# A change to a kernel

A Trainium2 kernel in raw Bass. Each change is traced through the code before it is run; then its result is given, and at the end why.

## The inputs

From the reference program:

~~~python
kernel_name = 'mk_sandwich_d1_jaxref_r4_9a8496'
~~~

The reference program's inputs, by name, type and shape:

~~~text
L0_attn_u: float32 [2, 2048, 256]
L0_attn_in_proj_w: float32 [1024, 256]
L0_attn_out_proj_w: float32 [256, 512]
L0_attn_fwd_conv_w: float32 [512, 1, 4]
L0_attn_fwd_conv_b: float32 [512]
L0_attn_fwd_x_proj_w: float32 [96, 512]
L0_attn_fwd_dt_w: float32 [512, 64]
L0_attn_fwd_dt_b: float32 [512]
L0_attn_fwd_A_log: float32 [512, 16]
L0_attn_fwd_D: float32 [512]
L0_attn_bwd_conv_w: float32 [512, 1, 4]
L0_attn_bwd_conv_b: float32 [512]
L0_attn_bwd_x_proj_w: float32 [96, 512]
L0_attn_bwd_dt_w: float32 [512, 64]
L0_attn_bwd_dt_b: float32 [512]
L0_attn_bwd_A_log: float32 [512, 16]
L0_attn_bwd_D: float32 [512]
L0_ffn_ln1_g: float32 [256]
L0_ffn_ln1_b: float32 [256]
L0_ffn_Wqkv: float32 [256, 768]
L0_ffn_Wproj: float32 [256, 256]
L0_ffn_ln2_g: float32 [256]
L0_ffn_ln2_b: float32 [256]
L0_ffn_Wgate: float32 [256, 8]
L0_ffn_W1: float32 [8, 256, 1024]
L0_ffn_b1: float32 [8, 1024]
L0_ffn_W2: float32 [8, 1024, 256]
L0_ffn_b2: float32 [8, 256]
~~~

## The kernel

This version passes the check below. Parts that the changes do not touch are left out, as marked.

~~~python
from contextlib import ExitStack
import concourse.bass as bass
from concourse import mybir
ACT = mybir.ActivationFunctionType
ALU = mybir.AluOpType
AX_X = mybir.AxisListType.X
F32 = mybir.dt.float32
BF16 = mybir.dt.bfloat16
I32 = mybir.dt.int32
U32 = mybir.dt.uint32
P = 128
B, L, D = 2, 2048, 256
NTOK = B * L
# ... lines 14 to 22 left out
KD = D // P
H, HD = 16, 16
# ... lines 25 to 27 left out
STACK = 6 * HD
# ... lines 29 to 92 left out
def tok_view(ap):
    return ap.rearrange("(b c j p) d -> b c p j d", b=B, c=NC, p=P)
def project_inputs(nc, k, u, in_wT, xin, sz):
    with Stage(nc, "proj") as s:
# ... lines 97 to 106 left out
        turn = [s.ps(f"turn{i}", [P, C]) for i in range(KD)]
# ... lines 108 to 119 left out
        def _(sp):
            sp.dma_start(w[:, :, :], in_wT.rearrange("(k p) m -> p k m", p=P)).then_inc(loaded_w, 16)
            sp.wait_ge(zeroed, 1)
            for b in range(B):
                sp.dma_start(xinv[b, :, :, 0:HALO], zeros[:, :, :]).then_inc(pads, 16)
                sp.dma_start(xinv[b, :, :, HALO + L:], zeros[:, :, :]).then_inc(pads, 16)
            with sp.Fori(0, B) as b:
# ... lines 127 to 133 left out
            sp.wait_ge(pads, 16 * 2 * B)
            for i in range(2):
                sp.wait_ge(stored_x[i], 16 * (B * NC // 2 + 1))
                sp.wait_ge(stored_z[i], 16 * (B * NC // 2 + 1))
        @block.gpsimd
        def _(pool):
            pool.memset(zeros[:, :, :], 0.0).then_inc(zeroed, 1)
            with pool.Fori(0, B) as b:
# ... lines 142 to 147 left out
        def _(dve):
# ... lines 149 to 152 left out
            with dve.Fori(0, B) as b:
                for c in range(NC):
# ... lines 155 to 172 left out
                    dve.tensor_copy(hT[:, 1, :], turn[1][:, :]).then_inc(h_dve, 1)
# ... lines 174 to 178 left out
        def _(act):
# ... lines 180 to 182 left out
            with act.Fori(0, B) as b:
                for c in range(NC):
# ... lines 185 to 191 left out
                    act.activation(hT[:, 0, :], turn[0][:, :], ACT.Copy).then_inc(h_act, 1)
# ... lines 193 to 197 left out
        def _(pe):
            pe.sem_inc(turned, 2)
            pe.wait_ge(loaded_w, 16)
            with pe.Fori(0, B) as b:
                for c in range(NC):
                    t = b * NC + c
                    pe.wait_ge(xn_done, t + 3)
                    for q in range(KD):
                        for j in range(JT):
                            last = pe.transpose(turn[q][:, j * P:(j + 1) * P], xn[:, j, q * P:(q + 1) * P],
# ... lines 208 to 222 left out
def scan_channels(nc, k, xin, y, convw, convb, xpw_dt, xpw_bc, dtw, dtb, alog, dskip):
    with Stage(nc, "scan") as s:
# ... lines 225 to 270 left out
        UNITS = B * NC * 2
        def all_units(eng, body):
            with eng.Fori(0, B) as b:
# ... lines 274 to 277 left out
        def _(sp):
# ... lines 279 to 282 left out
            def load(b, c, d, f):
                sp.wait_ge(conv_out, f * DT)
                hold(sp, k)
                at = c * C if d == 0 else (NC - 1 - c) * C + HALO
                sp.dma_start(xw[d][:, :, :], xinv[b][:, :, bass.ds(at, C + HALO)]).then_inc(loaded_x[d], 16)
            all_units(sp, load)
# ... lines 289 to 292 left out
        def _(pool):
# ... lines 294 to 301 left out
            with pool.Fori(0, B) as b:
# ... lines 303 to 428 left out
        def _(dve):
# ... lines 430 to 478 left out
            def scan(d, s0, n):
# ... lines 480 to 483 left out
                r = slice(None) if d == 0 else slice(None, None, -1)
# ... lines 485 to 624 left out
def mix_and_qkv(nc, k, y, sz, u, out_wT, g1, b1, wqkv, rope, x1, xf, qk, va):
    with Stage(nc, "mix") as s:
# ... lines 627 to 643 left out
        rc = [s.sb(f"rc{i}", [P, 2, 2, H, HD // 2]) for i in range(2)]
        rs = [s.sb(f"rs{i}", [P, 2, 2, H, HD // 2]) for i in range(2)]
        rot = [s.sb(f"rot{i}", [P, 2, H, HD]) for i in range(2)]
        rest = [s.sb(f"rest{i}", [P, 2, H, HD]) for i in range(2)]
        parts = s.sb("parts", [P, JT, 2, H, 6, HD], BF16)
        vt = [s.sb(f"vt{i}", [P, JT, H, HD + 1]) for i in range(2)]
        heads = [s.sb(f"heads{i}", [STACK, 4, 2, C], BF16) for i in range(H // 4)]
        turn = [s.ps(f"turn{i}", [P, C]) for i in range(2)]
        po = s.ps("po", [P, JT, D])
        pqk = s.ps("pqk", [P, 2, 2, H, HD // 2])
# ... lines 654 to 657 left out
        stored_h = s.sems(*[f"stored_h{i}" for i in range(H // 4)])
# ... lines 659 to 670 left out
        LAST = B * NC - 1
        def chunks(eng, body):
            with eng.Fori(0, B) as b:
# ... lines 674 to 676 left out
        def _(sp):
# ... lines 678 to 682 left out
            def load(b, c, t):
                i = t % 2 if isinstance(t, int) else c % 2
                sp.wait_ge(x1_read, t + 1)
                sp.wait_ge(gated_ok, t + 1)
                sp.dma_start(yf[i][:, :, :], y[b * (2 * NC) + (2 * c + 1)]).then_inc(loaded[i], 16)
                sp.dma_start(yb[i][:, :, :], y[b * (2 * NC) + (2 * (NC - 1 - c) + 2)]).then_inc(loaded[i], 16)
                sp.dma_start(z[i][:, :, :], szv[b, c]).then_inc(loaded[i], 16)
                sp.dma_start(ut[i][:, :, :], uv[b, c]).then_inc(loaded[i], 16)
            chunks(sp, load)
            load(0, 0, LAST + 1)
            load(0, 0, LAST + 2)
        @block.gpsimd
        def _(pool):
# ... lines 696 to 712 left out
            def chunk(b, c, t):
# ... lines 714 to 731 left out
                pool.dma_start(vav[b, c].rearrange("p j (h e) -> p j h e", h=H), vt[i][:, :, :, :]
# ... lines 733 to 735 left out
            pool.wait_ge(stored_x1, 16 * B * NC)
            pool.wait_ge(stored_xf, 16 * B * NC)
            for i in range(2):
                pool.wait_ge(stored_v[i], 16 * B * HB)
        @block.vector
        def _(dve):
# ... lines 742 to 795 left out
            def chunk(b, c, t):
                i, nth = c % 2, b * HB + c // 2
                for j in range(JT):
# ... lines 799 to 801 left out
                    for dst, which in ((co, 0), (si, 1)):
                        last = dve.tensor_tensor(
                            dst[:, :, :, :, :].rearrange("p w f h e -> p w (f h) e"),
                            pqk[:, :, :, :, :].rearrange("p w f h e -> p w (f h) e"),
                            tab[:, which, c, j, :, :].unsqueeze(2).broadcast_to([P, 2, 2 * H, HD // 2]), ALU.mult)
# ... lines 807 to 813 left out
                    dve.wait_ge(hd_turned, t * H)
# ... lines 815 to 825 left out
        def _(act):
# ... lines 827 to 829 left out
            def store_heads(b, c, t, g):
                act.wait_ge(hd_out, t * H + 4 * g + 5)
                for w in range(2):
                    act.dma_start(qk[b, 4 * g:4 * g + 4, w, :, c * C:c * C + C].rearrange("h r l -> r h l"),
                                  heads[g][:, :, w, :]).then_inc(stored_h[g], 16)
            act.preload_act_table_set(EXP_AND_LN)
            def gated_copy(n, m):
                act.wait_ge(g_turned, n * DT + m + 1)
                act.wait_ge(o_mm, n)
                act.activation(gT[:, m, :], turn[m % 2][:, :], ACT.Copy).then_inc(g_out, 1)
# ... lines 840 to 844 left out
            def h_copies(n):
                act.wait_ge(v_mm, n * JT)
                for m in range(KD):
                    act.wait_ge(h_turned, n * KD + m + 1)
                    act.activation(hT[:, m, :], turn[m % 2][:, :], ACT.Copy).then_inc(h_out, 1)
# ... lines 850 to 863 left out
            def chunk(b, c, t):
                i, nth = c % 2, b * HB + c // 2
                for j in range(JT):
# ... lines 867 to 870 left out
                    act.activation(vt[i][:, j, :, 0:HD], pv[:, :].rearrange("p (h e) -> p h e", h=H), ACT.Copy
# ... lines 872 to 878 left out
                for h in range(H):
                    g = h // 4
                    act.wait_ge(hd_turned, t * H + h + 1)
# ... lines 882 to 888 left out
                store_heads(b, c, t, H // 4 - 1)
                h_copies(t + 1)
            chunks(act, chunk)
            for g in range(H // 4):
                act.wait_ge(stored_h[g], 32 * B * NC)
        @block.tensor
        def _(pe):
            pe.wait_ge(loaded_w, 16 * NW)
            def turn_gated(n, m):
                if m == 0:
                    pe.wait_ge(gated_ok, n + 3)
                    pe.wait_ge(h_out, n * KD)
                if m >= 2:
                    pe.wait_ge(g_out, n * DT + m - 1)
                for j in range(JT):
                    last = pe.transpose(turn[m % 2][:, j * P:(j + 1) * P], gated[:, j, m * P:(m + 1) * P],
                                        k["ident"][:, :])
                last.then_inc(g_turned, 1)
            def out_project(n):
                pe.wait_ge(g_out, n * DT + DT)
                pe.wait_ge(n_ok, n * 3)
                for j in range(JT):
                    for m in range(DT):
                        last = pe.matmul(po[:, j, :], gT[:, m, j * P:(j + 1) * P], wo[:, m, :], start=m == 0,
                                         stop=m == DT - 1)
                last.then_inc(o_mm, 1)
            def turn_h(n):
                pe.wait_ge(h_ok, n * 2 + 2)
                pe.wait_ge(g_out, n * DT + DT)
                for m in range(KD):
                    for j in range(JT):
                        last = pe.transpose(turn[m % 2][:, j * P:(j + 1) * P], ht[:, j, m * P:(m + 1) * P],
                                            k["ident"][:, :])
                    last.then_inc(h_turned, 1)
            for m in range(DT):
                turn_gated(0, m)
            out_project(0)
            turn_h(0)
            def chunk(b, c, t):
                pe.wait_ge(h_out, t * KD + KD)
                for j in range(JT):
                    q = t * JT + j
                    pe.wait_ge(rc_ok, q)
                    for m in range(KD):
                        last = pe.matmul(pqk[:, :, :, :, :].rearrange("p w f h e -> p (w f h e)"),
                                         hT[:, m, j * P:(j + 1) * P], wq[:, m, 0:2 * D], start=m == 0, stop=m == 1)
                    last.then_inc(qk_mm, 1)
                    pe.wait_ge(v_out, q)
                    for m in range(KD):
                        last = pe.matmul(pv[:, :], hT[:, m, j * P:(j + 1) * P], wq[:, m, 2 * D:], start=m == 0,
                                         stop=m == 1)
                    last.then_inc(v_mm, 1)
                    if j < 2:
                        turn_gated(t + 1, 2 * j)
                        turn_gated(t + 1, 2 * j + 1)
                    if j == JT - 1:
                        out_project(t + 1)
                pe.wait_ge(spread, t * JT + JT)
                pe.wait_ge(lo_ok, t * JT + JT + 1)
                for h in range(H):
                    pe.wait_ge(hd_out, t * H + h)
                    for w in range(2):
                        for j in range(JT):
                            last = pe.transpose(ph[h % 2][:, w, j * P:(j + 1) * P],
                                                parts[:, j, w, h, :, :].rearrange("p a e -> p (a e)"),
                                                k["identb"][:, :])
                    last.then_inc(hd_turned, 1)
                turn_h(t + 1)
            chunks(pe, chunk)
def rope_tables():
    import numpy as np
    inv = (1.0 / np.float32(10000.0) ** (np.arange(0, HD, 2, dtype=np.float32) / np.float32(HD))).astype(np.float32)
    ang = np.arange(L, dtype=np.float32)[:, None] * inv
    t = np.stack([np.cos(ang), np.sin(ang)]).astype(np.float32)
    t = np.stack([t * np.float32(HD ** -0.5), t], 2)
    return np.ascontiguousarray(t.reshape(2, NC, JT, P, 2, HD // 2).transpose(0, 3, 1, 2, 4, 5))
def qkv_layout(w):
    import numpy as np
    w = np.asarray(w).reshape(D, H, 3, 2, HD // 2)
    qk = w[:, :, 0:2].transpose(0, 2, 3, 1, 4).reshape(D, 2 * D)
    return np.ascontiguousarray(np.concatenate([qk, w[:, :, 2].reshape(D, D)], 1))
def attend(nc, k, qk, va, pick_heads, attnT):
    KT = L // P
    QUAD = C // P
    WIDE = 2 * C
    second = [(qc, quad, half) for qc in range(NC) for quad in range(qc + 1) for half in range(2)]
    N2 = len(second)
    ends = [max(i for i, x in enumerate(second) if x[0] == qc) for qc in range(NC)]
# ... lines 977 to 983 stand in the diff
    assert sum(len(f) for f in first) == N1
    SPLIT_AT = max(st for st in range(N2) if first[st])
    TURN_AT = SPLIT_AT + 1
    PLACE_AT = TURN_AT + 1
    ROWS = STACK + 3
    SETS = 4
    with Stage(nc, "attend") as s:
        qt = [s.sb(f"qt{i}", [ROWS, L], BF16) for i in range(SETS)]
        kt_ = [s.sb(f"kt{i}", [ROWS, L], BF16) for i in range(SETS)]
        vall = s.sb("vall", [P, B * KT, H * (HD + 1)])
        vs = [s.sb(f"vs{i}", [P, KT, 32]) for i in range(2)]
        full = [s.sb(f"full{i}", [P, QUAD, C]) for i in range(2)]
        diag = [s.sb(f"diag{i}", [P, QUAD, C]) for i in range(2)]
        pick = s.sb("pick", [P, 2, 64])
        mx = s.sb("mx", [P, KT, JT])
        m = s.sb("m", [P, KT])
        mr = s.sb("mr", [P, KT])
        mparts = s.sb("mparts", [P, 3, KT], BF16)
        mrows = s.sb("mrows", [3 * KT, P], BF16)
        sums = [s.sb(f"sums{i}", [P, NC, C]) for i in range(2)]
        lden = s.sb("lden", [32, C])
        rden = s.sb("rden", [32, C])
        out = s.sb("out", [32, NC, C])
        s1 = [s.ps(f"s1_{i}", [P, C]) for i in range(2)]
        s2 = [s.ps(f"s2_{i}", [P, 2, C]) for i in range(2)]
        pv = s.ps("pv", [P, C])
        px = s.ps("px", [P, C])
        pm = s1[0][0:3 * KT, 0:P // 2].bitcast(BF16)
        loaded = s.sems(*[f"loaded{i}" for i in range(SETS)])
        (loaded_v, loaded_pick, mx_ok, ones_ok, filled, v_ok, s1_mm, s1_read, m_ok, hi_ok, mr_ok, mid_ok, lo_ok, m_turned,
         m_rows, m_in, s2_mm, s2_read, pv_ok, pv_out, added, lden_ok, rden_ok, out_ok) = s.sems(
            "loaded_v", "loaded_pick", "mx_ok", "ones_ok", "filled", "v_ok", "s1_mm", "s1_read", "m_ok", "hi_ok", "mr_ok",
            "mid_ok", "lo_ok", "m_turned", "m_rows", "m_in", "s2_mm", "s2_read", "pv_ok",
            "pv_out", "added", "lden_ok", "rden_ok", "out_ok")
        (stored,) = s.pool_dma_sems("stored")
        vav = va.rearrange("(t p) e -> p t e", p=P)
        NQ = N2 // 2
        quad_no = [i // 2 for i in range(N2)]
        def prob_buffer(st):
            qc, quad, _ = second[st]
            if quad == qc:
                return diag[qc % 2]
            return full[(qc * (qc - 1) // 2 + quad) % 2]
        def quads_back(st):
            own = prob_buffer(st)
            back = 1
            while prob_buffer((st - 2 * back) % N2) is not own:
                back += 1
            return back
        block = s.block()
        def heads(eng, body):
            with eng.Fori(0, B) as b:
                with eng.Fori(0, H // SETS) as turn:
                    for j in range(SETS):
                        hp = turn * (SETS // 2) + j // 2
                        body(b, hp, j % 2, b * H + turn * SETS + j, b * (H // 2) + hp, j, b * (H // SETS) + turn)
        @block.sync
        def _(sp):
            sp.dma_start(pick[:, :, :], pick_heads).then_inc(loaded_pick, 16)
            sp.dma_start(vall[:, :, :], vav).then_inc(loaded_v, 16)
            def load(src, j, n):
                sp.wait_ge(s2_mm, n * N2)
                sp.dma_start(qt[j][0:STACK, :], src[0]).then_inc(loaded[j], 16)
                sp.dma_start(kt_[j][0:STACK, :], src[1]).then_inc(loaded[j], 16)
# ... lines 1048 to 1054 stand in the diff
                pool.memset(kt_[j][STACK:ROWS, :], 1.0).then_inc(ones_ok, 1)
                pool.wait_ge(ones_ok, j + 1)
            for i in range(2):
                pool.memset(diag[i][:, :, :], 0.0).then_inc(filled, 1)
                pool.memset(vs[i][:, :, :], 0.0).then_inc(filled, 1)
            def head(b, hp, i, n, nth, j, turn):
                if i == 1:
                    pool.wait_ge(out_ok, (nth + 1) * NC)
                    hold(pool, k)
                    pool.dma_start(attnT[b, bass.ds(hp * 32, 32), :].rearrange("r (c l) -> r c l", c=NC),
                                   out[:, :, :]).then_inc(stored, 16)
            heads(pool, head)
            pool.wait_ge(stored, 16 * B * H // 2)
        @block.vector
        def _(dve):
            dve.memset(mx[:, :, :], -3.0e38).then_inc(mx_ok, 1)
            dve.sem_inc(s1_read, 2)
            dve.wait_ge(loaded_v, 16)
            dve.wait_ge(filled, 4)
            dve.wait_ge(mx_ok, 1)
            def maxima(n1, st):
                for j, (t, c) in enumerate(first[st]):
                    v = before1[st] + j
                    w = min(C, (t + 1) * P - c * C)
                    dve.wait_ge(s1_mm, n1 * N1 + v + 1)
                    if v == 0:
                        dve.wait_ge(m_ok, n1)
                    dve.tensor_reduce(mx[:, t, c:c + 1], s1[v % 2][:, 0:w], AX_X, ALU.max).then_inc(s1_read, 1)
            def split_max(n1):
                dve.wait_ge(s1_read, (n1 + 1) * N1 + 2)
                dve.wait_ge(lo_ok, n1)
                dve.tensor_reduce(m[:, :], mx[:, :, :], AX_X, ALU.max).then_inc(m_ok, 1)
                dve.wait_ge(m_ok, n1 + 1)
                dve.wait_ge(m_turned, n1)
                dve.tensor_scalar(mparts[:, 0, :], m[:, :], -1.0, None, ALU.mult).then_inc(hi_ok, 1)
                dve.wait_ge(hi_ok, n1 + 1)
                dve.scalar_tensor_tensor(out=mr[:, :], in0=m[:, :], scalar=-1.0, in1=mparts[:, 0, :], op0=ALU.mult,
                                         op1=ALU.subtract).then_inc(mr_ok, 1)
                dve.wait_ge(mr_ok, n1 + 1)
                dve.tensor_copy(mparts[:, 1, :], mr[:, :]).then_inc(mid_ok, 1)
                dve.wait_ge(mid_ok, n1 + 1)
                dve.tensor_tensor(mparts[:, 2, :], mr[:, :], mparts[:, 1, :], ALU.subtract).then_inc(lo_ok, 1)
            def copy_rows(n1):
# ... lines 1098 to 1107 stand in the diff
                dve.wait_ge(stored, nth * 16)
                dve.tensor_tensor(out[:, qc, :], px[0:32, :], rden[:, :], ALU.mult).then_inc(out_ok, 1)
            def head(b, hp, i, n, nth, j, turn):
                dve.wait_ge(pv_ok, n * NQ)
                dve.tensor_copy(vs[i][:, :, 0:HD + 1],
# ... lines 1113 to 1125 stand in the diff
        @block.scalar
        def _(act):
            act.sem_inc(s2_read, 2)
            act.preload_act_table_set(EXP_AND_LN)
            act.wait_ge(filled, 4)
            def place_max(j, n):
                act.wait_ge(m_rows, n + 1)
# ... lines 1133 to 1139 stand in the diff
                act.activation(sums[i][:, qc, :], pv[:, :], ACT.Copy).then_inc(pv_out, 1)
            def invert(nth, qc):
                v = nth * NC + qc
                act.wait_ge(added, v + 1)
                act.activation(lden[:, :], px[32:64, :], ACT.Ln).then_inc(lden_ok, 1)
                act.wait_ge(lden_ok, v + 1)
                act.wait_ge(out_ok, v)
                act.activation(rden[:, :], lden[:, :], ACT.Exp, scale=-1.0).then_inc(rden_ok, 1)
            def head(b, hp, i, n, nth, j, turn):
                for st, (qc, quad, half) in enumerate(second):
                    buf = prob_buffer(st)
                    if half == 0:
                        act.wait_ge(pv_ok, (n + 1) * NQ + quad_no[st] + 1 - quads_back(st))
                    act.wait_ge(s2_mm, (n + SETS - 1) * N2 + st + 1)
                    if quad < qc:
                        last = act.activation(buf[:, 2 * half:2 * half + 2, :], s2[st % 2][:, :, :], ACT.Exp)
                    else:
                        for r in range(2):
                            o = (2 * half + r) * P
                            last = act.activation(buf[:, 2 * half + r, o:], s2[st % 2][:, r, o:], ACT.Exp)
                    last.then_inc(s2_read, 1)
                    if st - 2 in ends:
                        evacuate(i, n, nth, ends.index(st - 2))
# ... lines 1163 to 1169 stand in the diff
            heads(act, head)
        @block.tensor
        def _(pe):
            pe.sem_inc(s2_mm, (SETS - 1) * N2)
            pe.sem_inc(pv_ok, NQ)
            pe.wait_ge(filled, 4)
            pe.wait_ge(ones_ok, 2)
            pe.wait_ge(loaded_pick, 16)
            def maxima(n1, j1, turn1, st, which=slice(None)):
                for at, (t, c) in list(enumerate(first[st]))[which]:
                    v = before1[st] + at
                    w = min(C, (t + 1) * P - c * C)
                    if v == 0:
                        pe.wait_ge(loaded[j1], turn1 * 32 + 32)
                        pe.wait_ge(m_rows, n1)
                    pe.wait_ge(s1_read, n1 * N1 + v + 1)
                    last = pe.matmul(s1[v % 2][:, 0:w], qt[j1][0:STACK, t * P:(t + 1) * P],
                                     kt_[j1][0:STACK, c * C:c * C + w], start=True, stop=c < t // JT)
                    if c == t // JT:
                        last = pe.matmul(s1[v % 2][:, w - P:w], k["identb"][:, :], k["mask_qk"][:, :], start=False,
                                         stop=True)
                    last.then_inc(s1_mm, 1)
            def turn_max(n1):
                pe.wait_ge(lo_ok, n1 + 1)
                pe.wait_ge(s1_read, (n1 + 1) * N1 + 2)
# ... lines 1195 to 1203 stand in the diff
                for r in tiles:
                    kt = quad * QUAD + 2 * half + r
                    o = (kt - qc * QUAD) * P if quad == qc else 0
                    last = pe.matmul(s2[st % 2][:, r, o:], kt_[j][:, kt * P:(kt + 1) * P],
                                     qt[j][:, qc * C + o:(qc + 1) * C], start=True, stop=quad < qc)
                    if quad == qc:
                        last = pe.matmul(s2[st % 2][:, r, o:o + P], k["identb"][:, :], k["mask_kq"][:, :],
                                         start=False, stop=True)
                if r == 1:
                    last.then_inc(s2_mm, 1)
            def values(n, i, st):
                qc, quad, _ = second[st]
                buf = prob_buffer(st)
                pe.wait_ge(s2_read, n * N2 + st + 1 + 2)
                if quad == 0 and qc == 0:
                    pe.wait_ge(v_ok, n + 1)
                if quad == 0:
                    pe.wait_ge(pv_out, n * NC + qc)
                for g in range(QUAD):
                    last = pe.matmul(pv[32 * g:32 * g + 32, :], vs[i][:, quad * QUAD + g, :], buf[:, g, :],
                                     start=quad == 0, stop=quad == qc, skip_group_check=True)
                last.then_inc(pv_ok, 1)
            def add(nth, qc):
                pe.wait_ge(pv_out, (nth * 2 + 1) * NC + qc + 1)
                pe.wait_ge(out_ok, nth * NC + qc)
                for i in range(2):
                    last = pe.matmul(px[0:64, :], pick[:, i, :], sums[i][:, qc, :], start=i == 0, stop=i == 1)
                last.then_inc(added, 1)
            def begin(n, j):
                pe.wait_ge(m_in, n * 48 + 48)
                for st in range(2):
                    scores(n, j, st)
            begin(0, 0)
            def head(b, hp, i, n, nth, j, turn):
# ... lines 1238 to 1252 stand in the diff
                        add(nth, ADD_AT[st])
                values(n, i, N2 - 3)
                begin(n + 1, (j + 1) % SETS)
                values(n, i, N2 - 1)
                if i == 1:
                    add(nth, NC - 1)
            heads(pe, head)
def head_picks():
    import numpy as np
    pick = np.zeros((4, 32, 2, 64), np.float32)
    for i in range(2):
        for r in range(HD):
            pick[:, r, i, HD * i + r] = 1
            pick[:, HD, i, 32 + HD * i + r] = 1
    return pick.reshape(P, 2, 64)
def route(nc, k, attnT, xf, wproj, g2, b2, wgate, expert_iota, x3, exp_in, slots, gates):
    with Stage(nc, "route") as s:
        at = [s.sb(f"at{i}", [P, KD, C]) for i in range(2)]
        xt = [s.sb(f"xt{i}", [P, JT, D]) for i in range(2)]
        wp = s.sb("wp", [P, KD, D])
        wg = s.sb("wg", [P, KD, E])
        gb = s.sb("gb", [P, 2, D])
        iota = s.sb("iota", [P, E])
        tri = s.sb("tri", [P, P], BF16)
        ones = s.sb("ones", [P, P], BF16)
        x3t = s.sb("x3t", [P, JT, D])
        ht = [s.sb(f"ht{i}", [P, JT, D]) for i in range(2)]
        hT = s.sb("hT", [P, KD, C])
        stats = s.sb("stats", [P, JT, 6])
        mv = s.sb("mv", [P, JT, 2])
        rstd = s.sb("rstd", [P, JT])
        lmax = s.sb("lmax", [P, JT])
        ex = s.sb("ex", [P, JT, E])
        den = s.sb("den", [P, JT])
        gt = s.sb("gt", [P, JT, E])
        top = s.sb("top", [P, JT, 8])
        topi = s.sb("topi", [P, JT, 8], U32)
        chosen = s.sb("chosen", [P, JT, 2])
        hot = s.sb("hot", [P, JT, 2, E])
        mask = s.sb("mask", [P, JT, E], BF16)
        base = s.sb("base", [P, E])
        rank = s.sb("rank", [P, JT, E])
        prod = s.sb("prod", [P, JT, 2, E])
        place = s.sb("place", [P, JT, 2])
        over = s.sb("over", [P, JT, 2])
        clipped = s.sb("clipped", [P, JT, 2])
        slot_f = s.sb("slot_f", [P, JT, 2])
        send = k["offsets"]
        po = s.ps("po", [P, JT, D])
        turn = [s.ps(f"turn{i}", [P, C]) for i in range(KD)]
        pg = s.ps("pg", [P, JT, E])
        pc = s.ps("pc", [P, JT + 1, E])
        loaded = s.sems("loaded0", "loaded1")
        sent = s.pool_dma_sems("sent0", "sent1")
        (stored_x3,) = s.pool_dma_sems("stored_x3")
        (loaded_w, tri0, tri_ok, base_ok, o_mm, x3_ok, st_ok, mv_ok, log_ok, rstd_ok, n_ok, h_ok,
         h_turned, h_out_a, h_out_d, g_mm, max_ok, sub_ok, ex_ok, sum_ok, rec_ok, gt_ok, top_ok, topi_ok,
         chosen_ok, hot_ok, mask_ok, c_mm, rank_ok, prod_ok, place_ok, over_ok, based, slot_ok, send_ok) = s.sems(
            "loaded_w", "tri0", "tri_ok", "base_ok", "o_mm", "x3_ok", "st_ok", "mv_ok", "log_ok",
            "rstd_ok", "n_ok", "h_ok", "h_turned", "h_out_a", "h_out_d", "g_mm", "max_ok", "sub_ok", "ex_ok",
            "sum_ok", "rec_ok", "gt_ok", "top_ok", "topi_ok", "chosen_ok", "hot_ok", "mask_ok", "c_mm", "rank_ok",
            "prod_ok", "place_ok", "over_ok", "based", "slot_ok", "send_ok")
        NW = 5
        HB = NC // 2
        atv = attnT.rearrange("b (m p) l -> b p m l", p=P)
        xfv, x3v = tok_view(xf), tok_view(x3)
        block = s.block()
        def chunks(eng, body):
            with eng.Fori(0, B) as b:
                for c in range(NC):
                    body(b, c, b * NC + c, c % 2, b * HB + c // 2)
        @block.sync
        def _(sp):
            for dst, src in ((wp[:, :, :], wproj.rearrange("(k p) m -> p k m", p=P)),
                             (wg[:, :, :], wgate.rearrange("(k p) m -> p k m", p=P)),
                             (gb[:, 0, :], g2.broadcast_to([P, D])), (gb[:, 1, :], b2.broadcast_to([P, D])),
                             (iota[:, :], expert_iota.broadcast_to([P, E]))):
                sp.dma_start(dst, src).then_inc(loaded_w, 16)
            def load(b, c, t, i, nth):
                sp.wait_ge(x3_ok, t + 1)
                sp.dma_start(at[i][:, :, :], atv[b, :, :, c * C:(c + 1) * C]).then_inc(loaded[i], 16)
                sp.dma_start(xt[i][:, :, :], xfv[b, c]).then_inc(loaded[i], 16)
            chunks(sp, load)
        @block.gpsimd
        def _(pool):
# ... lines 1338 to 1354 left out
            pool.wait_ge(stored_x3, 16 * B * NC)
            for i in range(2):
                pool.wait_ge(sent[i], 16 * B * HB * JT * 2)
        @block.vector
        def _(dve):
# ... lines 1360 to 1362 left out
            def chunk(b, c, t, i, nth):
# ... lines 1364 to 1389 left out
                dve.tensor_copy(hT[:, 1, :], turn[1][:, :]).then_inc(h_out_d, 1)
# ... lines 1391 to 1452 left out
        def _(act):
            def chunk(b, c, t, i, nth):
# ... lines 1455 to 1459 left out
                act.activation(hT[:, 0, :], turn[0][:, :], ACT.Copy).then_inc(h_out_a, 1)
# ... lines 1461 to 1465 left out
        def _(pe):
# ... lines 1467 to 1475 left out
            def chunk(b, c, t, i, nth):
# ... lines 1477 to 1479 left out
                for m in range(KD):
                    for j in range(JT):
                        last = pe.transpose(turn[m][:, j * P:(j + 1) * P], ht[i][:, j, m * P:(m + 1) * P],
# ... lines 1483 to 1500 left out
def run_experts(nc, k, exp_in, w1, b1, w2, b2, exp_out):
# ... lines 1502 to 1504 left out
    with Stage(nc, "experts") as s:
# ... lines 1506 to 1513 left out
        turn = [s.ps(f"turn{i}", [P, C]) for i in range(2)]
        ph = [s.ps(f"ph{i}", [P, C]) for i in range(3)]
        py = [s.ps(f"py{i}", [P, D]) for i in range(2)]
# ... lines 1517 to 1530 left out
        def _(sp):
            def load(e, i, nth):
                sp.wait_ge(done, e + 1)
                for dst, src in ((xt[i][:, :, :], xv[e]), (w1t[i][:, :, :], w1[e].rearrange("(k p) f -> p k f", p=P)),
                                 (b1t[i][:, :], b1[e].rearrange("p f -> p f")),
                                 (w2t[i][:, :, :], w2[e].rearrange("(f p) d -> p f d", p=P)),
                                 (b2t[i][:, :], b2[bass.ds(e, 1), :].broadcast_to([P, D]))):
                    sp.dma_start(dst, src).then_inc(loaded[i], 16)
            experts(sp, load)
# ... lines 1540 to 1550 left out
        def _(dve):
            def body(e, i, nth):
                for q in range(KD * CH):
# ... lines 1554 to 1556 left out
                    dve.tensor_copy(xT[:, m, ch * C:(ch + 1) * C], turn[q % 2][:, :]).then_inc(x_out, 1)
# ... lines 1558 to 1576 left out
        def _(pe):
            pe.sem_inc(done, 2)
            def body(e, i, nth):
                pe.wait_ge(loaded[i], nth * (16 * NL) + 16 * NL)
                for q in range(KD * CH):
# ... lines 1582 to 1584 left out
                    for j in range(JT):
                        t = ch * JT + j
                        last = pe.transpose(turn[q % 2][:, j * P:(j + 1) * P], xt[i][:, t, m * P:(m + 1) * P],
# ... lines 1588 to 1614 left out
def combine(nc, k, exp_out, slots, gates, x3, x1, out):
    with Stage(nc, "combine") as s:
# ... lines 1617 to 1633 left out
        def chunks(eng, body):
            with eng.Fori(0, B) as b:
# ... lines 1636 to 1638 left out
        def _(sp):
            def load(b, c, t, i, nth):
                sp.wait_ge(out_ok, t + 1)
                sp.dma_start(x3t[i][:, :, :], x3v[b, c]).then_inc(loaded[i], 16)
                sp.dma_start(x1t[i][:, :, :], x1v[b, c]).then_inc(loaded[i], 16)
            chunks(sp, load)
# ... lines 1645 to 1697 left out
        def _(act):
# ... lines 1699 to 1707 left out
            for i in range(2):
                act.wait_ge(stored[i], 16 * B * HB)
# ... lines 1710 to 1725 left out
def sandwich_block(nc, a, out):
    def scratch(name, shape, dt=F32):
        return nc.dram_tensor(f"scratch_{name}", shape, dt, kind="Internal").ap()
    xin = scratch("xin", (B, DI, L + 2 * HALO))
    sz = scratch("sz", (NTOK, DI))
    y = scratch("y", (2 * B * NC + 1, P, JT, DI))
    x1 = scratch("x1", (NTOK, D))
    xf = scratch("xf", (NTOK, D))
    qk = scratch("qk", (B, H, 2, STACK, L), BF16)
    va = scratch("va", (NTOK, H * (HD + 1)))
    attnT = scratch("attnT", (B, D, L))
# ... lines 1737 to 1739 left out
    with Stage(nc, "kept") as kept:
# ... lines 1741 to 1747 left out
        mix_and_qkv(nc, k, y, sz, a["u"], a["out_wT"], a["g1"], a["b1ln"], a["wqkv"], a["rope"], x1, xf, qk, va)
        attend(nc, k, qk, va, a["pick_heads"], attnT)
# ... lines 1750 to 1770 left out
def kernel(**inputs):
# ... lines 1772 to 1781 left out
    return np.asarray(r.results[0]["out_0_dram"]).reshape(B, L, D)
~~~

## The check

Each version is built for the chip and then run in the instruction-level simulator with its race detector on. The run must end, and the outputs must be finite and agree with the reference within bounds. A version can fail by a data race, a semaphore race, a deadlock, NaN or inf, wrong values, a read of memory that it has not written, or a refusal by the build. The simulator fills memory that was never written with NaN and refuses most reads of bytes that still belong to an earlier tile.

## Change 1, to the kernel above

~~~diff
--- before.py
+++ after.py
@@ -977,7 +977,7 @@
     ADD_AT = {ends[0] + 3: 0, ends[1] + 3: 1, ends[2] + 3: 2}
     units = [(t, c) for t in range(KT - 1, -1, -1) for c in range(t // JT + 1)]
     N1 = len(units)
-    FROM, TO = 0, 17
+    FROM, TO = 0, 18
     shares = [min(max(st - FROM, 0), TO - FROM) * N1 // (TO - FROM) for st in range(N2 + 1)]
     first = [units[shares[st]:shares[st + 1]] for st in range(N2)]
     before1 = [sum(len(f) for f in first[:st]) for st in range(N2)]
@@ -1048,7 +1048,8 @@
             def head(b, hp, i, n, nth, j, turn):
                 load((qk[b, hp * 2 + i, 0], qk[b, hp * 2 + i, 1]), j, n)
             heads(sp, head)
-            load((qk[0, 0, 0], qk[0, 0, 1]), 0, B * H)
+            for j in range(2):
+                load((qk[0, j, 0], qk[0, j, 1]), j, B * H + j)
         @block.gpsimd
         def _(pool):
             for j in range(SETS):
@@ -1098,10 +1099,11 @@
                 dve.wait_ge(m_turned, n1 + 1)
                 dve.wait_ge(m_in, n1 * 48)
                 dve.tensor_copy(mrows[:, :], pm).then_inc(m_rows, 1)
-            for st in range(N2):
-                maxima(0, st)
-            split_max(0)
-            copy_rows(0)
+            for n1 in range(2):
+                for st in range(N2):
+                    maxima(n1, st)
+                split_max(n1)
+                copy_rows(n1)
             def normalize(nth, qc):
                 v = nth * NC + qc
                 dve.wait_ge(rden_ok, v + 1)
@@ -1113,13 +1115,13 @@
                                 vall[:, bass.ds(b * KT, KT), bass.ds((hp * 2 + i) * (HD + 1), HD + 1)]
                                 ).then_inc(v_ok, 1)
                 for st in range(N2):
-                    maxima(n + 1, st)
+                    maxima(n + 2, st)
                     if st == SPLIT_AT:
-                        split_max(n + 1)
+                        split_max(n + 2)
                     if i == 1 and st - 2 in ADD_AT:
                         normalize(nth, ADD_AT[st - 2])
                     if st == TURN_AT:
-                        copy_rows(n + 1)
+                        copy_rows(n + 2)
                 if i == 1:
                     normalize(nth, NC - 1)
             heads(dve, head)
@@ -1133,7 +1135,8 @@
                 for part in range(3):
                     act.dma_start(qt[j][STACK + part:STACK + part + 1, :].rearrange("r (t q) -> r t q", q=P),
                                   mrows[part * KT:(part + 1) * KT, :]).then_inc(m_in, 16)
-            place_max(0, 0)
+            for j in range(2):
+                place_max(j, j)
             def evacuate(i, n, nth, qc):
                 act.wait_ge(pv_ok, (n + 1) * NQ + (ends[qc] + 1) // 2)
                 act.wait_ge(added, nth * NC)
@@ -1163,7 +1166,7 @@
                     if i == 1 and st - 1 in ADD_AT:
                         invert(nth, ADD_AT[st - 1])
                     if st == PLACE_AT:
-                        place_max((j + 1) % SETS, n + 1)
+                        place_max((j + 2) % SETS, n + 2)
                 evacuate(i, n, nth, NC - 1)
                 if i == 1:
                     invert(nth, NC - 1)
@@ -1195,9 +1198,10 @@
                 hold(pe, k)
                 pe.transpose(pm, mparts[:, :, :].rearrange("p a t -> p (a t)"), k["identb"][:, :]
                              ).then_inc(m_turned, 1)
-            for st in range(N2):
-                maxima(0, 0, 0, st)
-            turn_max(0)
+            for j in range(2):
+                for st in range(N2):
+                    maxima(j, j, 0, st)
+                turn_max(j)
             def scores(n, j, st, tiles=range(2)):
                 qc, quad, half = second[st]
                 pe.wait_ge(s2_read, n * N2 + st + 1)
@@ -1238,15 +1242,15 @@
                 for st in range(N2):
                     own = len(first[st])
                     cut = (max(own - 2, 0), max(own - 2, 0)) if st % 2 == 0 else (1, 2)
-                    maxima(n + 1, (j + 1) % SETS, turn + (j + 1) // SETS, st, slice(0, cut[0]))
+                    maxima(n + 2, (j + 2) % SETS, turn + (j + 2) // SETS, st, slice(0, cut[0]))
                     if st >= 2:
                         scores(n, j, st, [0])
-                    maxima(n + 1, (j + 1) % SETS, turn + (j + 1) // SETS, st, slice(cut[0], cut[1]))
+                    maxima(n + 2, (j + 2) % SETS, turn + (j + 2) // SETS, st, slice(cut[0], cut[1]))
                     if st >= 2:
                         scores(n, j, st, [1])
-                    maxima(n + 1, (j + 1) % SETS, turn + (j + 1) // SETS, st, slice(cut[1], None))
+                    maxima(n + 2, (j + 2) % SETS, turn + (j + 2) // SETS, st, slice(cut[1], None))
                     if st == TURN_AT:
-                        turn_max(n + 1)
+                        turn_max(n + 2)
                     if st % 2 == 0 and 0 < st < N2 - 2:
                         values(n, i, st - 1)
                     if i == 1 and st in ADD_AT:
~~~

### Trace

1. The hunks, in order.
 - H1: `TO` goes from 17 to 18. It touches `shares`, `first`, `before1`, `SPLIT_AT`, `TURN_AT`, `PLACE_AT`.
 - H2: SP ends with loads 32 and 33 into sets 0 and 1 (`qt`, `kt_`, `loaded[0..1]`).
 - H3: DVE prologue runs maxima, split and copy for n1 = 0, 1 (`mx`, `m`, `mr`, `mparts`, `mrows`, `pm` in bank `s1[0]`).
 - H4: the DVE head works on n+2.
 - H5: ACT prologue places heads 0 and 1 (`qt` rows 96 to 98, `m_in`).
 - H6: the ACT head places n+2 into set (j+2)%4.
 - H7: PE prologue runs maxima and `turn_max` for 0 and 1.
 - H8: the PE head runs maxima and `turn_max` for n+2.

2. H1 numbers. `C` = 512 from the one-bank tiles, so NC = 4, KT = 16 and QUAD = 4. N2 = 2*(1+2+3+4) = 20, ends = [1, 5, 11, 19], N1 = 4*10 = 40. shares[st] = min(st,18)*40//18, giving shares[17] = 37 and shares[18] = 40. The assertion on 40 units holds. `SPLIT_AT` = 17, `TURN_AT` = 18, `PLACE_AT` = 19, which is still below N2, so every `st == ...` test fires once per head. At st = 18 and 19 `first` is empty, and the slices (0,0) and (1,2) give nothing.

3. H2 against H8: are the loads present? `load` waits `s2_mm >= n*20`, with 60 added at the start. Loads 0 to 3 go at once. Load 4 needs 80, the end of head 0's scores, and its maxima run in head 2. In head 31 (j=3, turn=7), maxima(33) uses set 1 and turn 8, waiting for `loaded[1] >= 288`. Set 1 gets 8 loads in the loop plus load 33, 9*32 = 288. Head 30 needs `loaded[0] >= 288`, met by load 32. Load 33 waits for 660, which is head 29's scores. The overwrite of a set by load n+4 follows head n's scores, and head n's maxima ran earlier on PE, whose matmuls complete in program order. Closed by `sp.wait_ge(s2_mm, n * N2)`.

4. H3 and H7: prologue. PE maxima(1), v=0 waits `m_rows >= 1`, so it does not overwrite `pm` before copy_rows(0) has read it. DVE maxima(1), v=0 waits `m_ok >= 1` before rewriting `mx`. split_max(1) waits `s1_read >= 82` (2 + 80), `lo_ok >= 1`, and `m_turned >= 1` before it rewrites `mparts`. copy_rows(1) waits `m_in >= 48`, so `mrows` is free once the three DMAs of place_max(0) land. ACT issues those after `m_rows >= 1` and waits for `m_rows >= 2` next. No cycle appears. N1 is even, so `s1[v % 2]` alternates across heads.

5. `pe.wait_ge(ones_ok, 2)` with four sets: is set 2 or 3 unfilled? Pool waits `ones_ok` j+1 for all four memsets before the `filled` increments, and PE waits `filled >= 4`. Closed.

6. H4, H6, H8 in a middle head n: deadlock? PE at st 18 issues scores(18), then turn_max(n+2), which waits `lo_ok >= n+3`. DVE gives that at st 17. DVE must first pass normalize at st 16, which needs ACT invert at st 15, which needs PE add at st 14. PE reaches scores(15) needing only DVE reads up to st 15. ACT at st 16 (quad 8, two quads back) needs values(13), issued by PE at st 14.
 ACT at st 19 waits `m_rows >= n+3`. DVE's copy_rows(n+2) at st 18 needs `m_turned` from PE's st 18 and `m_in >= (n+2)*48` from place_max(n+1), issued in head n-1. PE's later `begin(n+1)` also needs (n+2)*48, already issued. values(17), values(19) and the last add need exp 17, exp 19 and the last evacuation. No engine waits on itself.

7. Does place_max(n+2) overwrite rows still read? Those rows of set (j+2)%4 were last read by head n-2's scores. ACT has waited `s2_mm >= (n+3)*20+20`, the end of head n's scores. The load into that set touches partitions 0 to 95 only, and the placed rows are 96 to 98. Closed.

8. Can `m_in` in flight satisfy the wrong wait? place_max(n+2) issues only after copy_rows(n+2), which waited for all (n+2)*48 counts. The two groups never overlap, so the (n+2)*48 in `begin(n+1)` is met only by earlier groups.

9. The last trip. Head 31 runs place_max(1, 33). Its three DMAs read `mrows`, write `qt[1]` rows 96 to 98, and raise `m_in` from 33*48 = 1584 to 34*48 = 1632. Which wait reaches 1632? PE's last is `begin(32)`: 32*48+48 = 1584. DVE's last is copy_rows(33): 33*48 = 1584. ACT has none on `m_in`. Before the change the last group was place_max(32), ending at 1584, and `begin(32)` at the end of head 31 waited for exactly that. With the distance now two heads, `begin` is still one ahead, so group 33 has no waiter.

10. Does anything else order that group? ACT goes on to `evacuate` and `invert`, waiting on `pv_ok`, `added`, `lden_ok` and `out_ok`; none follows from these DMAs. Pool's final wait is on `stored`, the output stores. ACT passing its DMA instructions means only that they were issued. The Trainium skill's DMA page says only the full semaphore increment means the data has landed, and that a queue does not order completion. The final SP loads do have waits (step 3), so only the three `m_in` DMAs are loose.

11. What follows at the end of the stage? The lines of `Stage` are left out, so whether its exit clears semaphores or drains DMAs is not visible. Printed stages end by waiting for their stores: `pads`, `stored_x`, `stored_h`, `stored`. That fits an exit that does not wait for DMA completion by itself. `attend` then gives back `m_in`, `mrows` and `qt[1]`. `route` names new semaphores that count from zero and new large tiles such as `at` and `xt`. If the exit clears `m_in`, the late +16s are unordered with the clear. If it does not, the DMA accesses race with `route`'s tiles in the reused bytes.

12. Space and operands: no tile, shape or PSUM tile is added. `qk[0, j, 0]` is in range for j = 0, 1. Neither adds a fault.

13. Weighing. The steady pipeline closes everywhere; its riskiest new access, the `qt` row placement, is closed by ACT's `s2_mm` wait. The one finding is the final three DMAs, whose increments to 1632 no instruction awaits. It is missing on every schedule. At the stage's end the semaphore's release or clear comes before any reuse of the tiles, so a semaphore race is the likelier first report, with a data race in `route` second. A stage exit that drains DMAs would let the version pass.

Verdict before the run: it fails with a semaphore race (chance of passing: 17 in 100).

### Result

The version failed with a semaphore race.

~~~text
SemaphoreRace: Pool (I-10517) clears semaphore 224:attend_m_in from 1632 to 0 but is not ordered after these increments of it, which may then land after it:
  Activation (I-8540) (incremented it to 1600)
  Activation (I-8541) (incremented it to 1616)
  Activation (I-8542) (incremented it to 1632)
~~~

## Trying a fix

Step 9 found this fault, and step 10 showed that nothing else orders it: the Activation increments to 1600, 1616 and 1632 are `place_max(1, 33)`, and Pool's clear of `attend_m_in` has no wait behind it. A repair must make ACT wait for 1632 before the stage ends.

~~~diff
--- before.py
+++ after.py
@@ -1172,4 +1172,5 @@
                     invert(nth, NC - 1)
             heads(act, head)
+            act.wait_ge(m_in, (B * H + 2) * 48)
         @block.tensor
         def _(pe):
~~~

Groups 0 to 33 give 34 * 48 = 1632, exactly what the new wait asks, so all three late DMAs land before ACT leaves the stage. No deadlock follows: they are already issued and need nothing from ACT. Loads 32 and 33 are awaited by PE. The remaining risk is a fault that this report hid, such as another unawaited access near the stage's end; the traced pipeline makes that unlikely. Chance of passing: 92 in 100.

The patched version passed the check.

The run confirms that the wait for 1632 closes the race in the simulator; the patched version was not run on a chip. The patch cures the fault and keeps the whole change. It gives up only the chance that ACT ends the stage while its last three DMAs are in flight. "A repair must make ACT wait" is too narrow: the same wait on Pool, beside `pool.wait_ge(stored, 16 * B * H // 2)`, would order its clear too.

## Why change 1 failed

The deciding rule, that a clear must be ordered after every increment, comes from the message. The Trainium skill's DMA page adds that a DMA semaphore must be 0 at first use, so on a chip a late +16 could leave a stale count; that was not run. Before the change, `begin`, one head ahead, awaited the last placement, which was also one head ahead.

The trace in hindsight. One detail of step 6 is false: PE does not reach `scores(15)` needing only DVE reads, since `pe.wait_ge(s2_read, n * N2 + st + 1)` also waits for ACT's exponentials up to st 13. The step's conclusion of no deadlock does not change. Step 9 decided the case.

Step 11 rested on left-out lines, since `Stage` is not printed. The message settles that doubt: Pool clears `m_in`, and no drain orders the three increments before it.

The data race in `route` that step 11 named as a second possibility was not reported. In the patched version the added wait covers the same three DMAs. Its pass also supports, for the simulator only, the closures of steps 3 to 8.

To carry over. When a software pipeline's producer is moved one iteration further ahead, compare the final count of each DMA semaphore with the largest value any engine waits for. A last DMA group that no consumer uses, and that no drain orders, still needs a completion wait before the stage clears its semaphore.
